# A change to a kernel

A Trainium2 kernel in raw Bass. Each change is traced through the code before it is run; then its result is given, and at the end why.

## The inputs

From the reference program:

~~~python
kernel_name = 'mk_hybrid_d1_jaxref_r8_7be352'
~~~

The reference program's inputs, by name, type and shape:

~~~text
L0_attn_a_x: float32 [2, 512, 256]
L0_attn_a_qkv: float32 [256, 768]
L0_attn_a_o_proj: float32 [256, 256]
L0_attn_a_gamma: float32 [256]
L0_attn_a_beta: float32 [256]
L0_attn_b_D_param: float32 [256]
L0_attn_b_log_dt: float32 [256]
L0_attn_b_A_real_log: float32 [256, 8]
L0_attn_b_A_imag: float32 [256, 8]
L0_attn_b_C_re: float32 [256, 8]
L0_attn_b_C_im: float32 [256, 8]
L0_ffn_gate_w: float32 [256, 768]
L0_ffn_up_w: float32 [256, 768]
L0_ffn_down_w: float32 [768, 256]
L0_ffn_gate_scale: float32 [768]
L0_ffn_up_scale: float32 [768]
L0_ffn_down_scale: float32 [256]
~~~

## The kernel

This version passes the check below. Parts that the changes do not touch are left out, as marked.

~~~python
from contextlib import ExitStack
import numpy as np
import concourse.bass as bass
from concourse import mybir
F32 = mybir.dt.float32
F16 = mybir.dt.float16
BF16 = mybir.dt.bfloat16
U32 = mybir.dt.uint32
I32 = mybir.dt.int32
ALU = mybir.AluOpType
ACT = mybir.ActivationFunctionType
AX_X = mybir.AxisListType.X
P = 128
EPS = 1e-5
MASKED = -3.0e38
WARM_UP = 14
WARM_BETWEEN = 8
ROUND = 1.5 * 2.0**23
FP8_LARGEST = 464.0
LOG2E = float(np.float32(np.log2(np.e)))
LN2_HI = 0.693145751953125
LN2_LO = float(np.log(2.0) - LN2_HI)
TWO_PI = [6.28125, 0.0019340515136718750, float(2 * np.pi - 6.28125 - 0.0019340515136718750)]
PI_BELOW = float(np.nextafter(np.float32(np.pi), np.float32(0)))
def hybrid_layer(nc, x, qkv, o_proj, gamma, beta, d_param, log_dt, a_real_log, a_imag, c_re, c_im,
                 gate_w, up_w, down_w, gate_scale, up_scale, down_scale, out):
    B, S, H = x.shape
    KEY = qkv.shape[1] // 3
    I = gate_w.shape[1]
    N = a_imag.shape[1]
    T = S // P
    C = H // P
    M = I // P
    K = B * T
    HN = C * N
    assert KEY == H and C == 2 and T == 4 and B == 2 and H * 2 == 512
    ctx = ExitStack()
    with ctx:
        def sb(name, shape, dt=F32):
            return ctx.enter_context(nc.sbuf_tensor(name, shape, dt))
        def sem(name):
            return ctx.enter_context(nc.semaphore(name))
# ... lines 43 to 47 left out
        x4 = x_in
        normed = sb("normed", [P, K, H])
        h_rows = sb("h_rows", [P, T, H])
        scaled_down = sb("scaled_down", [P, K, H])
# ... lines 52 to 72 left out
        down16 = sb("down16", [P, M, H], BF16)
        largest = sb("largest", [P, 4])
        beyond = sb("beyond", [P, 4])
        down_scale_all = sb("down_scale_all", [P, H])
# ... lines 77 to 97 left out
        bound = sb("bound", [P, 8, M])
        up_scales_fit = sb("up_scales_fit", [P, M])
        h_head = sb("h_head", [P, C, S], F16)
        h_tail = sb("h_tail", [P, C, S], F16)
        silu_table = sb("silu_table", [P, 1])
        gated = sb("gated", [P, 2, S])
        FUSED = 4
        fused = sb("fused", [P, FUSED, S])
        f_head = sb("f_head", [P, M, S], F16)
        f_tail = sb("f_tail", [P, M, S], F16)
        s4d_in = sb("s4d_in", [P, 4, HN])
        e_in = sb("e_in", [P, HN + C])
# ... lines 110 to 115 left out
        psum = ctx.enter_context(nc.psum_tensor("psum", [P, 8, 512], F32))
# ... lines 117 to 122 left out
        down_scale_loaded = sem("down_scale_loaded")
        taps_spread, taps_loaded, out_stored = sem("taps_spread"), sem("taps_loaded"), sem("out_stored")
        pool_step = sem("pool_step")
        ident_ready, consts_ready = sem("ident_ready"), sem("consts_ready")
# ... lines 127 to 151 left out
        gate_made, up_made, gated_ready = sem("gate_made"), sem("up_made"), sem("gated_ready")
        fused_ready, f_head_ready = sem("fused_ready"), sem("f_head_ready")
        f_tail_by_pool, f_tail_by_dve = sem("f_tail_by_pool"), sem("f_tail_by_dve")
        down_made, down_read = sem("down_made"), sem("down_read")
        x2_by_pool, x2_by_dve, x3_ready, lag_ready, x4_by_pool, x4_by_dve = sem("x2_by_pool"), sem("x2_by_dve"), sem("x3_ready"), sem("lag_ready"), sem("x4_by_pool"), sem("x4_by_dve")
        tanh_in, tanh_out, trig_in, trig_out, magnitude_ready, taps_ready = sem("tanh_in"), sem("tanh_out"), sem("trig_in"), sem("trig_out"), sem("magnitude_ready"), sem("taps_ready")
        POOL_TAILS = (1, 3, 4)
        DVE_TAILS = tuple(m for m in range(M) if m not in POOL_TAILS)
        BANK_WT, BANK_WQK, BANK_WVO, BANK_PARAMS, BANK_SCALES, BANK_NORMS = [4, 5, 3], 2, 3, 7, 4, 5
        BANK_Z = [[0, 1], [4, 5]]
        BANK_G = [[6, 7], [0, 1]]
        BANK_V = [[2, 3], [4, 5]]
        BANK_S, BANK_PT, BANK_O = [6, 7], [2, 3], [0, 1]
        raws = (gate_raw, up_raw, down_raw)
        I_ALL = slice(0, C * I)
        def flat(tensor):
            return tensor[:].rearrange("p c n -> p (c n)")
        lifted = (flat(x2)[:, I_ALL], flat(scaled_down)[:, I_ALL], flat(down_raw))
        BANK_H, BANK_GATE, BANK_UP, BANK_DOWN = [4, 5], [6, 2], [7, 3], [0, 1]
        x_tiles = x.rearrange("b (t p) h -> p (b t) h", p=P)
        out_tiles = out.rearrange("b (t p) h -> p (b t) h", p=P)
        tile_of = [(b, t) for b in range(B) for t in range(T)]
        block = ctx.enter_context(nc.Block())
        @block.sync
        def _(sp):
            def load_x(n):
                sp.dma_start(x_in[:, 2 * n:2 * n + 2, :], x_tiles[:, 2 * n:2 * n + 2, :]).then_inc(x_loaded[n], 16)
            def load_chunks(to, array, loaded):
                sp.dma_start(to, array.rearrange("(c p) n -> p c n", p=P)).then_inc(loaded, 16)
            def load_rows(to, vectors, loaded):
                at = 0
                for vector in vectors:
                    n = vector.shape[0] // P
                    sp.dma_start(to[at:at + n, :], vector.rearrange("(m p) -> m p", p=P)).then_inc(loaded, 16)
                    at += n
            load_x(0)
            load_chunks(qkv_sb[:, :, 0:KEY], qkv[:, 0:KEY], q_loaded)
            load_x(1)
            load_chunks(qkv_sb[:, :, KEY:2 * KEY], qkv[:, KEY:2 * KEY], k_loaded)
            load_rows(param_rows, (gamma, beta, log_dt, d_param), params_loaded)
            load_chunks(qkv_sb[:, :, 2 * KEY:], qkv[:, 2 * KEY:], v_loaded)
            load_x(2)
            load_x(3)
            load_chunks(wo_sb[:], o_proj, wo_loaded)
            load_rows(scale_rows, (gate_scale, up_scale), scales_loaded)
            load_chunks(gate_raw[:], gate_w, w_loaded[0])
            load_chunks(up_raw[:], up_w, w_loaded[1])
            load_chunks(down_raw[:], down_w, w_loaded[2])
            sp.dma_start(down_scale_all[:], down_scale.partition_broadcast(P)).then_inc(down_scale_loaded, 16)
            def store(tiles):
                sp.dma_start(out_tiles[:, tiles, :], x4[:, tiles, :]).then_inc(out_stored, 16)
            for k in (0, 2):
                sp.wait_ge(x4_by_pool, k + 2)
                store(slice(k, k + 2))
            for t in (0, 2):
                sp.wait_ge(x4_by_pool, T + t // 2 + 1)
                sp.wait_ge(x4_by_dve, t // 2 + 1)
                store(slice(T + t, T + t + 2))
            sp.wait_ge(out_stored, 16 * (K // 2))
        @block.gpsimd
        def _(pool):
            count = [0]
            def step(ins):
                count[0] += 1
                ins.then_inc(pool_step, 1)
                pool.wait_ge(pool_step, count[0])
            step(pool.memset(ident[:], 0.0))
            pool.affine_select(out=ident[:], in_=ident[:], compare_op=ALU.not_equal, fill=1.0, base=0,
                               pattern=[[-1, P]], channel_multiplier=1).then_inc(ident_ready, 1)
            step(pool.memset(neg_half[:], -0.5))
            def load_s4d(n, array, loaded):
                pool.dma_start(s4d_in[:, n, :].rearrange("p (c n) -> p c n", c=C),
                               array.rearrange("(c p) n -> p c n", p=P)).then_inc(loaded, 16)
            def inverse_std(n, k, count=1, twice=False, negative_mean=False):
                pool.wait_ge(stats_ready[n], k + count)
                factor, eps = (1.0 + EPS, EPS * EPS) if twice else (1.0, EPS)
                mark(pool.tensor_scalar(var_eps[:, n, k:k + count], mean_var[:, n, k:k + count, 1], factor, eps, ALU.mult, ALU.add))
                if negative_mean:
# ... lines 230 to 234 left out
                if not negative_mean:
                    return
                pool.wait_ge(rstd_ready[n], k + count)
                pool.tensor_tensor(neg_mean_rstd[:, n, k:k + count], mean_rstd[:, n, k:k + count],
                                   rstd[:, n, k:k + count], ALU.mult).then_inc(shift_ready[n], count)
            def mark(ins):
                count[0] += 1
                ins.then_inc(pool_step, 1)
            def settle():
                pool.wait_ge(pool_step, count[0])
            at = lambda n: s4d[:, n, 0:HN]
            omega, cr, ci, decay = s4d_in[:, 1, :], s4d_in[:, 2, :], s4d_in[:, 3, :], at(7)
            def product(n, left, right, op=ALU.mult):
                mark(pool.tensor_tensor(at(n), left, right, op))
# ... lines 249 to 270 left out
            def taps_middle():
                product(25, at(25), at(24), ALU.subtract)
                product(26, at(23), at(26), ALU.add)
                settle()
# ... lines 275 to 278 left out
                settle()
                product(32, at(31), at(30), ALU.subtract)
                product(34, at(33), at(34), ALU.add)
                settle()
# ... lines 283 to 290 left out
            def taps_end():
                parts = [s4d[:, n, 0:HN].rearrange("p (c n) -> p c n", c=C) for n in (33, 37)]
                width = N
                while width > 1:
                    width //= 2
                    for part in parts:
                        mark(pool.tensor_tensor(part[:, :, 0:width], part[:, :, 0:width], part[:, :, width:2 * width], ALU.add))
                    settle()
                mark(pool.tensor_scalar(s4d[:, 38, 0:C], parts[0][:, :, 0], 2.0, 1.0, ALU.mult, ALU.mult))
                settle()
                pool.tensor_tensor(taps[:, 0, :], s4d[:, 38, 0:C], d_params, ALU.add)
                pool.tensor_scalar(taps[:, 1, :], parts[1][:, :, 0], 2.0, 1.0, ALU.mult, ALU.mult).then_inc(taps_ready, 1)
            def constants():
                load_s4d(2, c_re, c_loaded)
                load_s4d(3, c_im, c_loaded)
                pool.memset(pos_half[:], 0.5)
                pool.memset(ones16[:], 1.0)
                pool.memset(ones[:], 1.0)
                step(pool.memset(mask[:], 0.0))
                pool.affine_select(out=mask[:], in_=mask[:], compare_op=ALU.is_ge, fill=MASKED, base=0,
                                   pattern=[[-1, P]], channel_multiplier=1)
                pool.tensor_copy(ident16[:], ident[:]).then_inc(consts_ready, 1)
            def x_plus_scales():
                step(pool.tensor_scalar(var_eps[:, 4, :], mean_var[:, 0, :, 1], EPS, 1.0, ALU.add, ALU.mult))
                step(pool.tensor_tensor(rstd[:, 4, :], var_eps[:, 4, :], neg_half[:], ALU.pow))
                pool.tensor_scalar(one_rstd[:], rstd[:, 4, :], 1.0, 1.0, ALU.add, ALU.mult)
                step(pool.tensor_tensor(mean_rstd[:, 0, :], mean_var[:, 0, :, 0], rstd[:, 4, :], ALU.mult))
                pool.tensor_scalar(neg_x_plus[:], mean_rstd[:, 0, :], -1.0, 1.0, ALU.mult,
                                   ALU.mult).then_inc(x_plus_scales_ready, 1)
            pieces = [slice(S * n, S * n + S) for n in range(C * I // S)]
            def round_weight(w, rounded, ready):
                pool.wait_ge(grid_ready, w + 1)
                for part in pieces:
                    mark(pool.tensor_tensor(lifted[w][:, part], flat(raws[w])[:, part], grid[w][:, part], ALU.add))
                settle()
                for part in pieces:
                    last = pool.tensor_tensor(flat(rounded)[:, part], lifted[w][:, part], grid[w][:, part], ALU.subtract)
                last.then_inc(ready, 1)
            def angle_squares():
                pool.wait_ge(trig_in, 1)
                mark(pool.tensor_tensor(at(27), decay, decay, ALU.mult))
                mark(pool.tensor_tensor(at(28), omega, omega, ALU.mult))
                pool.wait_ge(trig_out, 1)
                pool.tensor_scalar(at(15), at(10), -1.0, 1.0, ALU.mult, ALU.add)
                mark(pool.tensor_scalar(at(14), at(10), 2.0, 1.0, ALU.mult, ALU.mult))
                settle()
                pool.tensor_tensor(at(28), at(27), at(28), ALU.add).then_inc(angle_ready, 1)
# ... lines 338 to 360 left out
            def tail(n, m):
                pool.wait_ge(f_head_ready, M * n + m + 1)
                pool.tensor_tensor(f_tail[:, m, :], fused[:, m % FUSED, :], f_head[:, m, :],
                                   ALU.subtract).then_inc(f_tail_by_pool, 1)
            def residual(n, new, old, tiles, ready):
                for k in tiles:
                    pool.wait_ge(down_read, K * n + k + 1)
                    pool.tensor_tensor(new[:, k, :], scaled_down[:, k, :], old[:, k, :], ALU.add).then_inc(ready, 1)
            def lag_tap():
                pool.wait_ge(taps_loaded, 1)
                for t in range(T):
                    pool.wait_ge(z2_ready, t + 1)
                    mark(pool.tensor_tensor(x_lag[:, t, :], x_lag[:, t, :], taps_all[:, 1, :], ALU.mult))
            def add_lag(t):
                pool.tensor_tensor(x2_lag[:, t, :], x2[:, T + t, :], x_lag[:, t, :], ALU.add).then_inc(lag_ready, 1)
# ... lines 376 to 405 left out
        def _(act):
            def turned(w):
                act.wait_ge(w_turned_pe, w + 1)
                act.activation(w_turned[:, w, :, :].rearrange("p c n -> p (c n)"), psum[:, BANK_WT[w], :],
                               ACT.Copy).then_inc(w_turned_ready, 1)
            def xn_chunk(b):
                act.wait_ge(params_ready, 1)
                act.wait_ge(z_turned, C * b + 1)
                act.activation(xn_cols[:, b, 0, :], psum[:, BANK_Z[b][0], :], ACT.Identity, scale=gammas[:, 0:1],
                               bias=betas[:, 0:1]).then_inc(xn_by_act, 1)
            def g_part(b):
                act.wait_ge(g_made, C * b + 1)
                act.activation(g_cols[:, b, 0, :], psum[:, BANK_G[b][0], :], ACT.Copy,
                               scale=float(KEY) ** -0.5).then_inc(g_by_act, 1)
            def v_part(b):
                act.wait_ge(v_made, 2 * b + 1)
                act.activation(v_rows[:, b, 0:2, :].rearrange("p t n -> p (t n)"), psum[:, BANK_V[b][0], :],
                               ACT.Copy).then_inc(v_by_act, 1)
            act.dma_start(e_in[:, 0:HN].rearrange("p (c n) -> p c n", c=C),
                          a_real_log.rearrange("(c p) n -> p c n", p=P)).then_inc(a_loaded, 16)
# ... lines 426 to 433 left out
            act.wait_ge(wqk_made, 1)
            act.activation(wqk[:].rearrange("p c n -> p (c n)"), psum[:, BANK_WQK, :], ACT.Copy).then_inc(wqk_ready, 1)
            xn_chunk(0)
            turned(2)
# ... lines 438 to 442 left out
            act.wait_ge(wvo_made, 1)
            act.activation(wvo[:].rearrange("p c n -> p (c n)"), psum[:, BANK_WVO, :], ACT.Copy).then_inc(wvo_ready, 1)
            xn_chunk(1)
            act.wait_ge(trig_in, 1)
# ... lines 447 to 450 left out
            act.wait_ge(scales_turned, 1)
            act.activation(scales[:], psum[:, BANK_SCALES, 0:2 * M], ACT.Copy).then_inc(scales_ready, 1)
            def square_weights(w):
                act.wait_ge(w_loaded[w], 16)
                act.activation(square[w][:], flat(raws[w]), ACT.Square).then_inc(squares_ready, 1)
            def add_norm(k):
                act.wait_ge(x_plus_scales_ready, 1)
                act.activation(x_plus[:, k, :], x_in[:, k, :], ACT.Identity, scale=one_rstd[:, k:k + 1],
                               bias=neg_x_plus[:, k:k + 1]).then_inc(x_plus_ready, 1)
            def normalise(n, k, source):
                b, t = tile_of[k]
                act.wait_ge(shift_ready[n], k + 1 if n == 1 else 2 * b + t + 1)
                act.activation(h_rows[:, k % T, :], source[:, k, :], ACT.Identity, scale=rstd[:, n, k:k + 1],
                               bias=neg_mean_rstd[:, n, k:k + 1]).then_inc(h_ready[t // 2], 1)
            def exp_scores(k):
                W = P * (k % T + 1)
                act.wait_ge(max_ready, k + 1)
                if k >= 2:
                    act.wait_ge(probs_turned, k - 1)
                act.activation(probs[:, k % 2, 0:W], psum[:, BANK_S[k % 2], 0:W], ACT.Exp,
                               bias=neg_max[:, k:k + 1], accum_out=row_sum[:, k:k + 1]).then_inc(probs_ready, 1)
            def copy_probs(k):
                W = P * (k % T + 1)
                act.wait_ge(probs_turned, k + 1)
                if k >= 2:
                    act.wait_ge(attn_made, k - 1)
                act.activation(probs_cols[:, k % 2, 0:W], psum[:, BANK_PT[k % 2], 0:W],
                               ACT.Copy).then_inc(probs_cols_ready, 1)
            def copy_h(n):
                for c in range(C):
                    act.wait_ge(h_turned, C * n + c + 1)
                    act.activation(h_head[:, c, :], psum[:, BANK_H[c], :], ACT.Copy).then_inc(h_head_ready, 1)
            square_weights(0)
            exp_scores(0)
# ... lines 485 to 495 left out
                    add_norm(k + 2)
                if k >= 6:
                    normalise(1, 2 * (k - 6), x1)
                    normalise(1, 2 * (k - 6) + 1, x1)
            copy_probs(K - 1)
            copy_h(0)
            act.activation(silu_table[:], params[:, 0:1], ACT.Silu)
            def gate(n, m):
                act.wait_ge(gate_made, M * n + m + 1)
                act.activation(gated[:, m % 2, :], psum[:, BANK_GATE[m % 2], :], ACT.Silu,
                               scale=gate_scales[:, m:m + 1]).then_inc(gated_ready, 1)
            for n in range(2 * B):
                if n >= 1:
                    copy_h(n)
                gate(n, 0)
                for m in range(M):
                    if m + 1 < M:
                        gate(n, m + 1)
                    act.wait_ge(fused_ready, M * n + m + 1)
                    act.activation(f_head[:, m, :], fused[:, m % FUSED, :], ACT.Copy).then_inc(f_head_ready, 1)
                    if n == 0 and m == 0:
                        act.wait_ge(taps_spread, 1)
                        act.activation(taps_all[:].rearrange("p k h -> p (k h)"), psum[:, BANK_DOWN[1], :],
                                       ACT.Copy).then_inc(taps_loaded, 1)
                    if n == 0 and m in (1, 2):
                        for k in range(T + 2 * (m - 1), T + 2 * m):
                            normalise(1, k, x1)
                    if n == 1 and m == 2:
                        for t in range(T):
                            act.wait_ge(shift_ready[2], t + 1)
                            act.activation(x_lag[:, t, :], x2[:, t, :], ACT.Identity, scale=rstd[:, 2, t:t + 1],
                                           bias=neg_mean_rstd[:, 2, t:t + 1]).then_inc(z2_ready, 1)
                    if n in (1, 2) and m == 3:
                        for k in range(T * (n - 1), T * (n - 1) + 2):
                            normalise(3, k, x3)
        @block.vector
        def _(dve):
            count = [0]
            def step(ins):
                count[0] += 1
                ins.then_inc(dve_step, 1)
                dve.wait_ge(dve_step, count[0])
            def mark(ins):
                count[0] += 1
                ins.then_inc(dve_step, 1)
            def settle():
                dve.wait_ge(dve_step, count[0])
            def tile_stats(n, tiles, source):
                for k in tiles:
                    mark(dve.bn_stats(stats[:, n, k, :], source[:, k, :]))
                settle()
                for k in tiles:
                    dve.bn_aggr(mean_var[:, n, k, :], stats[:, n, k, :]).then_inc(stats_ready[n], 1)
            def normalise(tiles):
                for k in tiles:
                    dve.wait_ge(rstd_ready[0], k + 1)
                    dve.tensor_scalar(normed[:, k, :], x_in[:, k, :], mean_var[:, 0, k, 0:1], rstd[:, 0, k:k + 1],
                                      ALU.subtract, ALU.mult).then_inc(z_ready, 1)
            def first_stats(k):
                dve.wait_ge(x_loaded[k // 2], 16)
                tile_stats(0, [k, k + 1], x_in)
            def xn_chunk(b):
                dve.wait_ge(params_ready, 1)
                dve.wait_ge(z_turned, C * b + 2)
                dve.tensor_scalar(xn_cols[:, b, 1, :], psum[:, BANK_Z[b][1], :], gammas[:, 1:2], betas[:, 1:2],
                                  ALU.mult, ALU.add).then_inc(xn_by_dve, 1)
            def g_chunk(b):
                dve.wait_ge(g_made, C * b + 2)
                dve.tensor_scalar(g_cols[:, b, 1, :], psum[:, BANK_G[b][1], :], float(KEY) ** -0.5, None,
                                  ALU.mult).then_inc(g_by_dve, 1)
            def v_half(b):
                dve.wait_ge(v_made, 2 * b + 2)
                dve.tensor_copy(v_rows[:, b, 2:4, :].rearrange("p t n -> p (t n)"),
                                psum[:, BANK_V[b][1], :]).then_inc(v_by_dve, 1)
            W2 = HN + C
            st = lambda n, w=HN: s4d[:, n, 0:w]
            def exp_reduce():
                dve.wait_ge(a_loaded, 32)
                step(dve.tensor_scalar(st(0, W2), e_in[:], LOG2E, ROUND, ALU.mult, ALU.add))
                step(dve.tensor_scalar(st(0, W2), st(0, W2), -ROUND, None, ALU.add))
                step(dve.scalar_tensor_tensor(out=st(1, W2), in0=st(0, W2), scalar=-LN2_HI, in1=e_in[:], op0=ALU.mult, op1=ALU.add))
                step(dve.scalar_tensor_tensor(out=st(2, W2), in0=st(0, W2), scalar=-LN2_LO, in1=st(1, W2), op0=ALU.mult, op1=ALU.add))
                step(dve.tensor_scalar(st(4, W2), st(0, W2), -127.0, 128.0, ALU.max, ALU.min))
                dve.tensor_scalar(two_k[:], st(4, W2), 127.0, 2.0**23, ALU.add, ALU.mult).then_inc(tanh_in, 1)
            def exp_finish():
                dve.wait_ge(tanh_in, 1)
                dve.wait_ge(tanh_out, 1)
                step(dve.tensor_scalar(st(4, W2), st(3, W2), -1.0, 1.0, ALU.mult, ALU.add))
                step(dve.reciprocal(st(5, W2), st(4, W2)))
                step(dve.scalar_tensor_tensor(out=st(6, W2), in0=st(3, W2), scalar=1.0, in1=st(5, W2), op0=ALU.add, op1=ALU.mult))
                step(dve.tensor_tensor(st(7, W2), st(6, W2), two_k[:].bitcast(F32), ALU.mult))
            def exp_times_dt():
                dve.wait_ge(omega_loaded, 16)
                for c in range(C):
                    dt = s4d[:, 7, HN + c:HN + c + 1]
                    cs = slice(N * c, N * c + N)
                    dve.tensor_scalar(s4d[:, 8, cs], s4d[:, 7, cs], dt, -1.0, ALU.mult, ALU.mult)
                    mark(dve.tensor_scalar(s4d[:, 13, cs], s4d_in[:, 1, cs], dt, None, ALU.mult))
                settle()
            def reduce_angle():
                step(dve.tensor_scalar(st(14), st(13), 1.0 / (2.0 * np.pi), ROUND, ALU.mult, ALU.add))
                step(dve.tensor_scalar(st(14), st(14), -ROUND, None, ALU.add))
                for part in TWO_PI:
                    step(dve.scalar_tensor_tensor(out=st(13), in0=st(14), scalar=-part, in1=st(13), op0=ALU.mult, op1=ALU.add))
                dve.tensor_scalar(st(9), st(13), -PI_BELOW, PI_BELOW, ALU.max, ALU.min).then_inc(trig_in, 1)
            def magnitude():
                dve.wait_ge(angle_ready, 1)
                dve.reciprocal(st(16), st(15))
                dve.reciprocal(st(29), st(28)).then_inc(magnitude_ready, 1)
            def weight_grid(w):
                dve.wait_ge(w_loaded[w], 16)
                step(dve.tensor_scalar(grid[w][:].bitcast(U32), flat(raws[w]).bitcast(U32), 0x7F800000, None, ALU.bitwise_and))
                dve.tensor_scalar(grid[w][:], grid[w][:], 2.0**-6, 1.5 * 2.0**20, ALU.max, ALU.mult).then_inc(grid_ready, 1)
            halves = [slice(M * H // 2 * n, M * H // 2 * (n + 1)) for n in range(2)]
            def lift_down():
                dve.wait_ge(grid_ready, 3)
                for part in halves:
                    mark(dve.tensor_tensor(flat(down_raw)[:, part], flat(down_raw)[:, part], grid[2][:, part], ALU.add))
            def lower_down():
                settle()
                for part in halves:
                    last = dve.tensor_tensor(flat(down_q)[:, part], flat(down_raw)[:, part], grid[2][:, part], ALU.subtract)
                last.then_inc(down_rounded, 1)
            def largest_weight(w):
                rounded = (gate16, up16, down_q)[w]
                mark(dve.tensor_reduce(largest[:, w:w + 1], flat(rounded), AX_X, ALU.max, apply_absolute_value=True))
            def mark_beyond():
                settle()
                step(dve.tensor_reduce(largest[:, 3:4], largest[:, 0:3], AX_X, ALU.max))
                dve.tensor_scalar(beyond[:, 0:1], largest[:, 3:4], FP8_LARGEST, None, ALU.is_gt).then_inc(beyond_ready, 1)
            def void_beyond():
                dve.wait_ge(beyond_summed, 1)
                dve.tensor_scalar(beyond[:, 1:2], psum[:, BANK_H[0], 0:1], 0.0, 3e38, ALU.is_gt,
                                  ALU.mult).then_inc(beyond_read, 1)
                dve.wait_ge(beyond_read, 1)
                step(dve.tensor_scalar(beyond[:, 2:3], beyond[:, 1:2], 3e38, None, ALU.mult))
                step(dve.tensor_tensor(beyond[:, 3:4], beyond[:, 2:3], beyond[:, 2:3], ALU.subtract))
                step(dve.tensor_scalar(down_scale_all[:], down_scale_all[:], beyond[:, 3:4], None, ALU.add))
            def read_norms():
                dve.wait_ge(norms_made, 1)
                mark(dve.tensor_scalar(bound[:, 0, :], psum[:, BANK_NORMS, 0:M], 2.26, 5e-4, ALU.mult, ALU.add))
                dve.tensor_scalar(bound[:, 1, :], psum[:, BANK_NORMS, M:2 * M], 2.26, 5e-4, ALU.mult,
                                  ALU.add).then_inc(norms_read, 1)
            def bound_gate_up():
                dve.wait_ge(norms_read, 1)
                dve.wait_ge(scales_ready, 1)
                mark(dve.tensor_tensor(bound[:, 2, :], gate_scales, up_scales, ALU.mult))
                settle()
                mark(dve.tensor_tensor(bound[:, 2, :], bound[:, 2, :], bound[:, 2, :], ALU.mult))
                mark(dve.tensor_tensor(bound[:, 1, :], bound[:, 1, :], bound[:, 0, :], ALU.mult))
                settle()
                dve.scalar_tensor_tensor(out=bound[:, 3, :], in0=bound[:, 1, :], scalar=65536.0, in1=bound[:, 2, :],
                                         op0=ALU.mult, op1=ALU.mult).then_inc(bound_squared, 1)
            def fit_powers():
                dve.wait_ge(bound_ready, 1)
                step(dve.tensor_scalar(bound[:, 5, :].bitcast(U32), bound[:, 4, :].bitcast(U32), 0x7F800000, None, ALU.bitwise_and))
                step(dve.tensor_scalar(bound[:, 6, :], bound[:, 5, :], 2.0**-80, 2.0**-14, ALU.max, ALU.mult))
                step(dve.reciprocal(bound[:, 7, :], bound[:, 6, :]))
                dve.tensor_tensor(up_scales_fit[:], up_scales, bound[:, 7, :], ALU.mult).then_inc(fit_ready, 1)
            def h_tails(n):
                for c in range(C):
                    dve.wait_ge(h_head_ready, C * n + c + 1)
                    dve.tensor_tensor(h_tail[:, c, :], psum[:, BANK_H[c], :], h_head[:, c, :],
                                      ALU.subtract).then_inc(h_tail_ready, 1)
            def row_max(k):
                dve.wait_ge(scores_made, k + 1)
                dve.tensor_reduce(neg_max[:, k:k + 1], psum[:, BANK_S[k % 2], 0:P * (k % T + 1)], AX_X, ALU.max,
                                  negate=True).then_inc(max_ready, 1)
            def attention_out(k):
                dve.wait_ge(probs_ready, k + 1)
                step(dve.reciprocal(inv_sum[:, k:k + 1], row_sum[:, k:k + 1]))
                dve.wait_ge(attn_made, k + 1)
                dve.wait_ge(x_plus_ready, k + 1)
                dve.scalar_tensor_tensor(out=x1[:, k, :], in0=psum[:, BANK_O[k % 2], 0:H], scalar=inv_sum[:, k:k + 1],
                                         in1=x_plus[:, k, :], op0=ALU.mult, op1=ALU.add).then_inc(x1_ready, 1)
                dve.wait_ge(x1_ready, k + 1)
                tile_stats(1, [k], x1)
# ... lines 673 to 677 left out
            dve.wait_ge(params_turned, 1)
            dve.tensor_copy(params[:], psum[:, BANK_PARAMS, 0:4 * C]).then_inc(params_ready, 1)
            exp_finish()
            xn_chunk(0)
# ... lines 682 to 696 left out
            dve.wait_ge(gate_up_ready, 1)
            largest_weight(0)
            magnitude()
            v_half(1)
            for k in range(2, K):
                row_max(k)
                if k == 5:
                    read_norms()
                    bound_gate_up()
                if k == K - 1:
                    fit_powers()
                attention_out(k - 2)
            attention_out(K - 2)
            h_tails(0)
            attention_out(K - 1)
            dve.wait_ge(down_scale_loaded, 16)
            def ffn_scale(j):
                k, t = j % K, j % T
                dve.wait_ge(down_made, j // 2 + 1)
                dve.tensor_tensor(scaled_down[:, k, :], psum[:, BANK_DOWN[t // 2], H * (t % 2):H * (t % 2) + H],
                                  down_scale_all[:], ALU.mult).then_inc(down_read, 1)
            def x2_stats(tiles):
                b, t = tile_of[tiles[0]]
                dve.wait_ge(x2_by_pool, 3 * b + (1 if t == 0 else 3))
                dve.wait_ge(x2_by_dve, b + 1)
                tile_stats(2, tiles, x2)
            def x3_stats(tiles):
                dve.wait_ge(x3_ready, tiles[-1] + 1)
                tile_stats(3, tiles, x3)
            def add_x1(k):
                dve.wait_ge(down_read, k + 1)
                dve.tensor_tensor(x2[:, k, :], scaled_down[:, k, :], x1[:, k, :], ALU.add).then_inc(x2_by_dve, 1)
            def s4d_begin(tiles):
                dve.wait_ge(taps_loaded, 1)
                for k in tiles:
                    mark(dve.scalar_tensor_tensor(out=normed[:, k, :], in0=x2[:, k, :], scalar=mean_var[:, 2, k, 0:1],
                                                  in1=taps_all[:, 0, :], op0=ALU.subtract, op1=ALU.mult))
            def s4d_end(tiles):
                settle()
                for k in tiles:
                    b, t = tile_of[k]
                    dve.wait_ge(rstd_ready[2], k + 1)
                    if b:
                        dve.wait_ge(lag_ready, t + 1)
                    dve.scalar_tensor_tensor(out=x3[:, k, :], in0=normed[:, k, :], scalar=rstd[:, 2, k:k + 1],
                                             in1=x2_lag[:, t, :] if b else x2[:, k, :], op0=ALU.mult,
                                             op1=ALU.add).then_inc(x3_ready, 1)
            def norm_rows(k):
                dve.wait_ge(rstd_ready[3], k + 1)
                dve.tensor_scalar(h_rows[:, k % T, :], x3[:, k, :], mean_var[:, 3, k, 0:1], rstd[:, 3, k:k + 1],
                                  ALU.subtract, ALU.mult).then_inc(h_ready[1], 1)
            def fuse(n, m):
                i = M * n + m
                dve.wait_ge(gated_ready, i + 1)
                dve.wait_ge(up_made, i + 1)
                if i >= FUSED and (m - FUSED) % M in POOL_TAILS:
                    dve.wait_ge(f_tail_by_pool, len(POOL_TAILS) * ((i - FUSED) // M) + POOL_TAILS.index((m - FUSED) % M) + 1)
                dve.scalar_tensor_tensor(out=fused[:, m % FUSED, :], in0=psum[:, BANK_UP[m % 2], :],
                                         scalar=up_scales_fit[:, m:m + 1], in1=gated[:, m % 2, :],
                                         op0=ALU.mult, op1=ALU.mult).then_inc(fused_ready, 1)
            def tail(n, m):
                dve.wait_ge(f_head_ready, M * n + m + 1)
                dve.tensor_tensor(f_tail[:, m, :], fused[:, m % FUSED, :], f_head[:, m, :],
                                  ALU.subtract).then_inc(f_tail_by_dve, 1)
            for n in range(2 * B):
                if n >= 1:
                    h_tails(n)
                    for j in range(T * (n - 1), T * n):
                        ffn_scale(j)
                if n in (1, 2):
                    tiles = list(range(T * (n - 1), T * n))
                    first, second = tiles[:2], tiles[2:]
                    add_x1(tiles[1])
                    x2_stats(first)
                    fuse(n, 0)
                    x2_stats(second)
                    fuse(n, 1)
                    tail(n, 0)
                    s4d_begin(first)
                    s4d_end(first)
                    fuse(n, 2)
                    x3_stats(first)
# ... lines 779 to 789 left out
                    tail(n, 5)
                else:
                    for m in range(M):
                        fuse(n, m)
                        if m in DVE_TAILS:
                            tail(n, m)
                        if n == 0 and m == 1:
                            dve.wait_ge(gate_up_ready, 2)
                            largest_weight(1)
                        if n == 0 and m == 3:
                            dve.wait_ge(down_rounded, 1)
                            largest_weight(2)
                    if n == 0:
                        mark_beyond()
            def add_x3(t):
                k = T + t
                dve.wait_ge(down_read, K + k + 1)
                dve.tensor_tensor(x4[:, k, :], scaled_down[:, k, :], x3[:, k, :], ALU.add).then_inc(x4_by_dve, 1)
            for t in (1, 3):
                ffn_scale(3 * T + t - 1)
                ffn_scale(3 * T + t)
                add_x3(t)
        @block.tensor
        def _(pe):
            def column(bank, start, width):
                return psum[:, bank, start:start + width]
            pe.wait_ge(ident_ready, 1)
            def warm_up(times):
                for n in range(times):
                    pe.transpose(column(BANK_NORMS, 0, P), ident[:], ident[:])
            warm_up(WARM_UP)
            def turn_w(w, loaded):
                pe.wait_ge(loaded, 16)
                for kc in range(C):
                    for c in range(C):
                        last = pe.transpose(column(BANK_WT[w], kc * H + c * P, P),
                                            qkv_sb[:, c, w * KEY + kc * P:w * KEY + kc * P + P], ident[:])
                last.then_inc(w_turned_pe, 1)
            def fold(bank, left, right):
                for c in range(C):
                    for kc in range(C):
                        last = pe.matmul(column(bank, c * H, H), w_turned[:, left, kc, c * P:c * P + P], right(kc),
                                         start=(kc == 0), stop=(kc == C - 1))
                return last
            def turn_z(b, tiles=range(T)):
                for t in tiles:
                    pe.wait_ge(z_by_act if b else z_ready, t + 1)
                    for c in range(C):
                        turned = pe.transpose(column(BANK_Z[b][c], t * P, P), normed[:, T * b + t, c * P:c * P + P], ident[:])
                        if t == T - 1:
                            turned.then_inc(z_turned, 1)
            def make_g(b):
                pe.wait_ge(xn_by_act, b + 1)
                pe.wait_ge(xn_by_dve, b + 1)
                for j in range(C):
                    for c in range(C):
                        last = pe.matmul(column(BANK_G[b][j], 0, S), wqk[:, c, j * P:j * P + P], xn_cols[:, b, c, :],
                                         start=(c == 0), stop=(c == C - 1))
                    last.then_inc(g_made, 1)
            def make_v(b):
                for t in range(T):
                    for c in range(C):
                        last = pe.matmul(column(BANK_V[b][t // 2], H * (t % 2), H), xn_cols[:, b, c, t * P:t * P + P],
                                         wvo[:, c, :], start=(c == 0), stop=(c == C - 1))
                    if t % 2:
                        last.then_inc(v_made, 1)
            turn_w(0, q_loaded)
            warm_up(WARM_BETWEEN)
            turn_w(1, k_loaded)
            pe.wait_ge(params_loaded, 64)
            pe.transpose(column(BANK_PARAMS, 0, 4 * C), param_rows[:], ident[0:4 * C, 0:4 * C]).then_inc(params_turned, 1)
            turn_z(0, (0, 1))
            pe.wait_ge(w_turned_ready, 2)
# ... lines 863 to 871 left out
            def scores(k):
# ... lines 873 to 882 left out
                W = P * (i + 1)
                for j in range(C):
                    pe.matmul(column(BANK_S[k % 2], 0, W), g_cols[:, b, j, i * P:i * P + P], xn_cols[:, b, j, 0:W],
                              start=(j == 0), stop=(j == C - 1))
                pe.matmul(column(BANK_S[k % 2], i * P, P), ident16[:], mask[:], start=False, stop=True,
                          skip_group_check=True).then_inc(scores_made, 1)
            def turn_probs(k):
                pe.wait_ge(probs_ready, k + 1)
                if k == 0:
                    pe.wait_ge(v_by_act, 1)
                    pe.wait_ge(v_by_dve, 1)
                if k >= 2:
                    pe.wait_ge(probs_cols_ready, k - 1)
                for t in range(k % T + 1):
                    last = pe.transpose(column(BANK_PT[k % 2], t * P, P), probs[:, k % 2, t * P:t * P + P], ident[:])
                last.then_inc(probs_turned, 1)
            def attend(k):
                b, i = tile_of[k]
                pe.wait_ge(probs_cols_ready, k + 1)
                if k == T:
                    pe.wait_ge(v_by_act, 2)
                    pe.wait_ge(v_by_dve, 2)
                if k >= 2:
                    pe.wait_ge(x1_ready, k - 1)
                for t in range(i + 1):
                    last = pe.matmul(column(BANK_O[k % 2], 0, H), probs_cols[:, k % 2, t * P:t * P + P],
                                     v_rows[:, b, t, :], start=(t == 0), stop=(t == i))
                last.then_inc(attn_made, 1)
            def channel_norms():
                pe.wait_ge(squares_ready, 2)
                pe.wait_ge(v_by_dve, 2)
                for w in range(2):
                    for m in range(M):
                        for c in range(C):
                            last = pe.matmul(column(BANK_NORMS, M * w + m, 1), square[w][:, c * I + m * P:c * I + m * P + P],
                                             ones16[:, 0:1], start=(c == 0), stop=(c == C - 1))
                last.then_inc(norms_made, 1)
            def turn_h(n, half, first=False):
                pe.wait_ge(h_ready[half], n * 2 + 2)
                if not first:
                    pe.wait_ge(h_tail_ready, n * C)
                for c in range(C):
                    for t in (2 * half, 2 * half + 1):
                        last = pe.transpose(column(BANK_H[c], t * P, P), h_rows[:, t, c * P:c * P + P], ident[:])
                    if half == 1:
                        last.then_inc(h_turned, 1)
            turn_z(1)
            pe.wait_ge(wvo_ready, 1)
# ... lines 931 to 933 left out
            pe.wait_ge(xn_by_act, 2)
            pe.transpose(column(BANK_SCALES, 0, 2 * M), scale_rows[:], ident[0:2 * M, 0:2 * M]).then_inc(scales_turned, 1)
            make_g(1)
            scores(1)
# ... lines 938 to 946 left out
            pe.wait_ge(norms_read, 1)
            turn_h(0, 0, first=True)
            turn_probs(K - 1)
            attend(K - 2)
            turn_h(0, 1, first=True)
            attend(K - 1)
            pe.wait_ge(gate_up_ready, 2)
            def gate_up(n, m):
                for w, banks, made, read in ((gate16, BANK_GATE, gate_made, gated_ready), (up16, BANK_UP, up_made, fused_ready)):
                    if m >= 2:
                        pe.wait_ge(read, n * M + (m - 1))
                    for part, ready in ((h_head, h_head_ready), (h_tail, h_tail_ready)):
                        for c in range(C):
                            if m == 0 and w is gate16:
                                pe.wait_ge(ready, n * C + (c + 1))
                            last = pe.matmul(column(banks[m % 2], 0, S), w[:, c, m * P:m * P + P], part[:, c, :],
                                             start=(part is h_head and c == 0), stop=(part is h_tail and c == C - 1))
                    last.then_inc(made, 1)
            def down(n, m):
                if m in POOL_TAILS:
                    pe.wait_ge(f_tail_by_pool, n * len(POOL_TAILS) + (POOL_TAILS.index(m) + 1))
                else:
                    pe.wait_ge(f_tail_by_dve, n * len(DVE_TAILS) + (DVE_TAILS.index(m) + 1))
                pe.wait_ge(down_ready, m + 1)
                if n == 0 and m == 0:
                    pe.wait_ge(taps_loaded, 1)
                for t in range(T):
                    for part in (f_head, f_tail):
                        last = pe.matmul(column(BANK_DOWN[t // 2], H * (t % 2), H), part[:, m, t * P:t * P + P],
                                         down16[:, m, :], start=(m == 0 and t % 2 == 0 and part is f_head),
                                         stop=(m == M - 1 and part is f_tail), skip_group_check=True)
                    if m == M - 1 and t % 2:
                        last.then_inc(down_made, 1)
            def spread_taps():
                pe.wait_ge(taps_ready, 1)
                pe.wait_ge(x1_ready, K)
                for k in range(2):
                    for c in range(C):
                        last = pe.matmul(column(BANK_DOWN[1], k * H + c * P, P), taps[:, k, c:c + 1].to_broadcast([P, P]),
                                         ident[:], start=True, stop=True)
                last.then_inc(taps_spread, 1)
            LAG = 3
            def ffn_pass(n):
                for m in range(M):
                    gate_up(n, m)
                    if n == 0 and m == 1:
                        spread_taps()
                    if n == 2 and m == 1:
                        pe.wait_ge(beyond_ready, 1)
                        pe.matmul(column(BANK_H[0], 0, 1), ones[:], beyond[:, 0:1], start=True,
                                  stop=True).then_inc(beyond_summed, 1)
                    if m >= LAG:
                        down(n, m - LAG)
            for n in range(2 * B):
                ffn_pass(n)
                if n == 2 * B - 1:
                    break
                if n == 2:
                    pe.wait_ge(beyond_read, 1)
                turn_h(n + 1, 0)
                down(n, M - 3)
                turn_h(n + 1, 1)
                down(n, M - 2)
                down(n, M - 1)
            for m in range(M - LAG, M):
                down(2 * B - 1, m)
_INS = ['x', 'qkv', 'o_proj', 'gamma', 'beta', 'd_param', 'log_dt', 'a_real_log', 'a_imag', 'c_re', 'c_im',
        'gate_w', 'up_w', 'down_w', 'gate_scale', 'up_scale', 'down_scale']
def kernel(L0_attn_a_x, L0_attn_a_qkv, L0_attn_a_o_proj, L0_attn_a_gamma, L0_attn_a_beta, L0_attn_b_D_param,
           L0_attn_b_log_dt, L0_attn_b_A_real_log, L0_attn_b_A_imag, L0_attn_b_C_re, L0_attn_b_C_im, L0_ffn_gate_w,
           L0_ffn_up_w, L0_ffn_down_w, L0_ffn_gate_scale, L0_ffn_up_scale, L0_ffn_down_scale):
    import concourse.bacc as bacc
    from concourse.bass_utils import run_bass_kernel_spmd
    given = (L0_attn_a_x, L0_attn_a_qkv, L0_attn_a_o_proj, L0_attn_a_gamma, L0_attn_a_beta, L0_attn_b_D_param,
             L0_attn_b_log_dt, L0_attn_b_A_real_log, L0_attn_b_A_imag, L0_attn_b_C_re, L0_attn_b_C_im, L0_ffn_gate_w,
             L0_ffn_up_w, L0_ffn_down_w, L0_ffn_gate_scale, L0_ffn_up_scale, L0_ffn_down_scale)
    nc = bacc.Bacc("TRN2", target_bir_lowering=False, num_devices=1)
    arrays, aps = {}, []
    for name, value in zip(_INS, given):
        array = np.ascontiguousarray(value)
        arrays[f"in_{name}"] = array
        aps.append(nc.dram_tensor(f"in_{name}", array.shape, mybir.dt.from_np(array.dtype), kind="ExternalInput").ap())
    out = nc.dram_tensor("out", arrays["in_x"].shape, F32, kind="ExternalOutput").ap()
    hybrid_layer(nc, *aps, out)
    result = run_bass_kernel_spmd(nc, [arrays], core_ids=[0])
    return result.results[0]["out"]
~~~

## The check

Each version is built for the chip and then run in the instruction-level simulator with its race detector on. The run must end, and the outputs must be finite and agree with the reference within bounds. A version can fail by a data race, a semaphore race, a deadlock, NaN or inf, wrong values, a read of memory that it has not written, or a refusal by the build. The simulator fills memory that was never written with NaN and refuses most reads of bytes that still belong to an earlier tile. The race detector takes semaphore waits and drains, with what follows from them, as order. Queue order serves between TensorE's matmuls and transposes, except in the row-tile case below; on another engine it does not order a compute instruction's write after an earlier compute instruction's read, whatever the distance. It also counts as data races, when nothing orders them, two engines on one PSUM bank and 32-partition quadrant, reads included; two matmuls from different row tiles of one tiling mode into one bank and quadrant; and two Pool instructions in which different Q7 cores both read or both write the same 16 partitions, the cores being counted from each operand's start partition. A wait on an engine's compute instruction covers its earlier compute instructions. Most reads of SBUF or PSUM bytes last written under another tensor's name are refused, padding included.

## Change 1, to the kernel above

~~~diff
--- before.py
+++ after.py
@@ -171,6 +171,14 @@
         x_tiles = x.rearrange("b (t p) h -> p (b t) h", p=P)
         out_tiles = out.rearrange("b (t p) h -> p (b t) h", p=P)
         tile_of = [(b, t) for b in range(B) for t in range(T)]
+        BANK_LAST = BANK_DOWN + BANK_H
+        def down_columns(n, t):
+            if n == 2 * B - 1:
+                return psum[:, BANK_LAST[t], 0:H]
+            return psum[:, BANK_DOWN[t // 2], H * (t % 2):H * (t % 2) + H]
+        HALVES = (slice(0, S // 2), slice(S // 2, S))
+        def parts_of(n, m):
+            return enumerate(HALVES) if n == 2 * B - 1 and m == M - 1 else [(0, slice(0, S))]
         block = ctx.enter_context(nc.Block())
         @block.sync
         def _(sp):
@@ -203,11 +211,12 @@
             for k in (0, 2):
                 sp.wait_ge(x4_by_pool, k + 2)
                 store(slice(k, k + 2))
-            for t in (0, 2):
-                sp.wait_ge(x4_by_pool, T + t // 2 + 1)
-                sp.wait_ge(x4_by_dve, t // 2 + 1)
-                store(slice(T + t, T + t + 2))
-            sp.wait_ge(out_stored, 16 * (K // 2))
+            sp.wait_ge(x4_by_pool, T + 1)
+            sp.wait_ge(x4_by_dve, 1)
+            store(slice(T, T + 2))
+            sp.wait_ge(x4_by_pool, T + 2)
+            store(slice(T + 2, T + 3))
+            sp.wait_ge(out_stored, 16 * (K // 2 + 1))
         @block.gpsimd
         def _(pool):
             count = [0]
@@ -511,8 +520,9 @@
                 for m in range(M):
                     if m + 1 < M:
                         gate(n, m + 1)
-                    act.wait_ge(fused_ready, M * n + m + 1)
-                    act.activation(f_head[:, m, :], fused[:, m % FUSED, :], ACT.Copy).then_inc(f_head_ready, 1)
+                    for part, cols in parts_of(n, m):
+                        act.wait_ge(fused_ready, M * n + m + part + 1)
+                        act.activation(f_head[:, m, cols], fused[:, m % FUSED, cols], ACT.Copy).then_inc(f_head_ready, 1)
                     if n == 0 and m == 0:
                         act.wait_ge(taps_spread, 1)
                         act.activation(taps_all[:].rearrange("p k h -> p (k h)"), psum[:, BANK_DOWN[1], :],
@@ -528,6 +538,8 @@
                     if n in (1, 2) and m == 3:
                         for k in range(T * (n - 1), T * (n - 1) + 2):
                             normalise(3, k, x3)
+            act.wait_ge(x4_by_dve, 2)
+            act.dma_start(out_tiles[:, K - 1, :], x4[:, K - 1, :]).then_inc(out_stored, 16)
         @block.vector
         def _(dve):
             count = [0]
@@ -712,9 +724,8 @@
             dve.wait_ge(down_scale_loaded, 16)
             def ffn_scale(j):
                 k, t = j % K, j % T
-                dve.wait_ge(down_made, j // 2 + 1)
-                dve.tensor_tensor(scaled_down[:, k, :], psum[:, BANK_DOWN[t // 2], H * (t % 2):H * (t % 2) + H],
-                                  down_scale_all[:], ALU.mult).then_inc(down_read, 1)
+                dve.wait_ge(down_made, j // 2 + 1 if j < 3 * T else 3 * T // 2 + j % T + 1)
+                dve.tensor_tensor(scaled_down[:, k, :], down_columns(j // T, t), down_scale_all[:], ALU.mult).then_inc(down_read, 1)
             def x2_stats(tiles):
                 b, t = tile_of[tiles[0]]
                 dve.wait_ge(x2_by_pool, 3 * b + (1 if t == 0 else 3))
@@ -751,13 +762,15 @@
                 dve.wait_ge(up_made, i + 1)
                 if i >= FUSED and (m - FUSED) % M in POOL_TAILS:
                     dve.wait_ge(f_tail_by_pool, len(POOL_TAILS) * ((i - FUSED) // M) + POOL_TAILS.index((m - FUSED) % M) + 1)
-                dve.scalar_tensor_tensor(out=fused[:, m % FUSED, :], in0=psum[:, BANK_UP[m % 2], :],
-                                         scalar=up_scales_fit[:, m:m + 1], in1=gated[:, m % 2, :],
-                                         op0=ALU.mult, op1=ALU.mult).then_inc(fused_ready, 1)
+                for _, cols in parts_of(n, m):
+                    dve.scalar_tensor_tensor(out=fused[:, m % FUSED, cols], in0=psum[:, BANK_UP[m % 2], cols],
+                                             scalar=up_scales_fit[:, m:m + 1], in1=gated[:, m % 2, cols],
+                                             op0=ALU.mult, op1=ALU.mult).then_inc(fused_ready, 1)
             def tail(n, m):
-                dve.wait_ge(f_head_ready, M * n + m + 1)
-                dve.tensor_tensor(f_tail[:, m, :], fused[:, m % FUSED, :], f_head[:, m, :],
-                                  ALU.subtract).then_inc(f_tail_by_dve, 1)
+                for part, cols in parts_of(n, m):
+                    dve.wait_ge(f_head_ready, M * n + m + part + 1)
+                    dve.tensor_tensor(f_tail[:, m, cols], fused[:, m % FUSED, cols], f_head[:, m, cols],
+                                      ALU.subtract).then_inc(f_tail_by_dve, 1)
             for n in range(2 * B):
                 if n >= 1:
                     h_tails(n)
@@ -805,10 +818,12 @@
                 k = T + t
                 dve.wait_ge(down_read, K + k + 1)
                 dve.tensor_tensor(x4[:, k, :], scaled_down[:, k, :], x3[:, k, :], ALU.add).then_inc(x4_by_dve, 1)
-            for t in (1, 3):
-                ffn_scale(3 * T + t - 1)
+            for t in (0, 1):
                 ffn_scale(3 * T + t)
-                add_x3(t)
+            add_x3(1)
+            for t in (2, 3):
+                ffn_scale(3 * T + t)
+            add_x3(3)
         @block.tensor
         def _(pe):
             def column(bank, start, width):
@@ -962,20 +977,21 @@
                             last = pe.matmul(column(banks[m % 2], 0, S), w[:, c, m * P:m * P + P], part[:, c, :],
                                              start=(part is h_head and c == 0), stop=(part is h_tail and c == C - 1))
                     last.then_inc(made, 1)
-            def down(n, m):
+            def down(n, m, tiles=range(T)):
+                later = 1 if n == 2 * B - 1 and m == M - 1 and tiles[0] >= T // 2 else 0
                 if m in POOL_TAILS:
                     pe.wait_ge(f_tail_by_pool, n * len(POOL_TAILS) + (POOL_TAILS.index(m) + 1))
                 else:
-                    pe.wait_ge(f_tail_by_dve, n * len(DVE_TAILS) + (DVE_TAILS.index(m) + 1))
+                    pe.wait_ge(f_tail_by_dve, n * len(DVE_TAILS) + (DVE_TAILS.index(m) + 1 + later))
                 pe.wait_ge(down_ready, m + 1)
                 if n == 0 and m == 0:
                     pe.wait_ge(taps_loaded, 1)
-                for t in range(T):
+                for t in tiles:
                     for part in (f_head, f_tail):
-                        last = pe.matmul(column(BANK_DOWN[t // 2], H * (t % 2), H), part[:, m, t * P:t * P + P],
-                                         down16[:, m, :], start=(m == 0 and t % 2 == 0 and part is f_head),
+                        last = pe.matmul(down_columns(n, t), part[:, m, t * P:t * P + P], down16[:, m, :],
+                                         start=(m == 0 and (t % 2 == 0 or n == 2 * B - 1) and part is f_head),
                                          stop=(m == M - 1 and part is f_tail), skip_group_check=True)
-                    if m == M - 1 and t % 2:
+                    if m == M - 1 and (t % 2 or n == 2 * B - 1):
                         last.then_inc(down_made, 1)
             def spread_taps():
                 pe.wait_ge(taps_ready, 1)
@@ -1008,8 +1024,10 @@
                 turn_h(n + 1, 1)
                 down(n, M - 2)
                 down(n, M - 1)
-            for m in range(M - LAG, M):
-                down(2 * B - 1, m)
+            down(2 * B - 1, M - 3)
+            for t in range(T):
+                for m in (M - 2, M - 1):
+                    down(2 * B - 1, m, (t,))
 _INS = ['x', 'qkv', 'o_proj', 'gamma', 'beta', 'd_param', 'log_dt', 'a_real_log', 'a_imag', 'c_re', 'c_im',
         'gate_w', 'up_w', 'down_w', 'gate_scale', 'up_scale', 'down_scale']
 def kernel(L0_attn_a_x, L0_attn_a_qkv, L0_attn_a_o_proj, L0_attn_a_gamma, L0_attn_a_beta, L0_attn_b_D_param,
~~~

### Trace

1. The hunks in order:
   - New helpers: `BANK_LAST` = [0,1]+[4,5] = [0,1,4,5], `down_columns`, `HALVES` (0:256, 256:512) and `parts_of`.
   - SP: the last four tiles go out as `slice(4,6)` and `slice(6,7)`, with a final wait of 16*5.
   - ACT: the `f_head` copy loops over parts.
   - ACT: a new DMA of tile 7 after the loops, waiting on `x4_by_dve` 2.
   - DVE `ffn_scale`: new `down_made` counts, and its source comes from `down_columns`.
   - DVE `fuse` and `tail`: split by parts.
   - DVE ending: order is 12, 13, `add_x3(1)`, 14, 15, `add_x3(3)`.
   - PE `down`: `tiles` argument, `later`, start flag and `down_made` changed.
   - PE ending: tile-major for m = M-2, M-1.

2. Constants. `tail(n, 5)` closes a middle pass, and six `down` calls cover a pass, so M = 6. With B = 2 there are passes 0..3. POOL_TAILS = (1,3,4) and DVE_TAILS = (0,2,5). T = 4, K = 8, S = 512, H = 256. The split happens only at n = 3, m = 5, and 5 is a DVE tail, so the Pool's `tail` never meets a split tile. The names used by the helpers (`BANK_DOWN`, `BANK_H`) are bound above them. `enumerate(HALVES)` is created afresh at each call, so it is not exhausted by an earlier engine.

3. Does `fused_ready` still agree? Passes 0..2 give 18; in pass 3, m = 0..4 give 19..23, and m = 5 gives 24 and 25. ACT waits `M * n + m + part + 1` = 18+5+0+1 = 24, then 25. The PE reader `pe.wait_ge(read, n * M + (m - 1))` peaks at 22. Nothing later in the program counts past the extra increment.

4. `f_head_ready`: 23 after m = 4, then 24 and 25. DVE `tail(3,5)` waits 24 and 25. The Pool's largest wait is m = 4, 18+4+1 = 23. For part 0 the DVE subtract reads `fused[:, 1, 0:256]` and `f_head[:, 5, 0:256]`. Both are finished, since 24 follows ACT's copy, which waited for that fuse half. DVE issues both fuses before either tail, so ACT's wait for 25 cannot cycle.

5. Slot reuse at i = 23: `fused` slot 5 % 4 = 1 held m = 1. `(m - FUSED) % M` = 1 is a Pool tail, and the wait is 3*((23-4)//6)+0+1 = 10, the Pool's tail of pass 3, m = 1. That tail itself waited on ACT's `f_head` of m = 1, so both readers are done before either half is written. The wait stands ahead of the part loop.

6. `f_tail_by_dve`: passes 0..2 give 9; pass 3 gives 10 (m=0), 11 (m=2), 12 and 13 (m=5 halves). `down(3,5,(0,))` and `(1,)` have `tiles[0]` below 2, so later = 0 and the wait is 9+2+1 = 12; tiles 2 and 3 wait 13. Tiles 0,1 read columns 0:256, tiles 2,3 read 256:512, matching the halves. `f_tail` half 0 done implies its `f_head` half done. `down(3,4,(t,))` waits on the Pool count 9+3 = 12, which is the final Pool tail.

7. Overwriting f_head[5] and f_tail[5] while the PE still reads them from pass 2? ACT's copy sits behind `gate_made` of pass 3, and DVE's fuse behind `up_made`. Both PE increments come after `down(2,5)` in PE order, and a wait on an engine's compute instruction covers its earlier compute instructions. The halves are inside that order.

8. Are banks 4 and 5 free when pass 3 writes them? `down(3,0)` is reached at m = 3. Before it `gate_up(3,0)` waited `h_head_ready` 7, 8 and `h_tail_ready` 7, 8. Those are ACT's `copy_h(3)` and DVE's `h_tails(3)`, the last readers of banks 4 and 5. The `beyond` column in bank 4 belongs to pass 2; its read is closed by `pe.wait_ge(beyond_read, 1)` before `turn_h(3, 0)`. No `turn_h` follows in pass 3, because the loop breaks. GATE uses 6, 2 and UP 7, 3, so the four banks are disjoint from those in flight.

9. Banks 0 and 1 at `down(3,0)`: DVE runs `ffn_scale(8..11)` before `fuse(3,0)` and `tail(3,0)`, and `down(3,0)` waits for count 10, that tail. The pass 2 reads are therefore finished.

10. Start flags. For n = 3, m = 0 every tile starts with its `f_head` matmul. The Trainium skill's PSUM page says that a first matmul clears the whole 2 KiB bank's bits on the quadrants written; two tiles' open groups in one bank, each with its own start, would lose sums. Here tile t owns bank `BANK_LAST[t]`, so four starts touch four different banks. The transposes that left bits set in 4 and 5 are cleared. Later matmuls (m = 1..5, head and tail) accumulate. Each tile receives m = 0..3 from the full calls, then 4 and 5 from the tile loop: six channels, none twice. For passes 0..2 the expressions reduce to the old ones.

11. `down_made`: two per pass, 6 after pass 2. In pass 3 the condition `t % 2 or n == 3` gives 7, 8, 9, 10. `ffn_scale(12..15)` waits 6 + t + 1 = 7..10, while j = 11 waits 6. When DVE reads bank 0 for tile 0, PE is writing bank 1; then 1 against 4, then 4 against 5. Is there a PSUM bank conflict? A bank is read only after its last matmul, and the PE never returns to it. Operands are [P, 256] fp32, one PSUM input per DVE instruction, which is legal.

12. `down_read`: one per `ffn_scale`, in order 13, 14, 15, 16. `add_x3(1)` has k = 5 and waits 8+5+1 = 14, and `ffn_scale(13)` is that increment. `add_x3(3)` waits 16. The Pool's `residual` formula gives 13 and 15 for k = 4, 6; its calls are left out, and the untouched `x4_by_pool` waits (T+1, T+2) retain their meaning.

13. Stores. SP waits Pool 5 and DVE 1: tiles 4 and 5 written. Pool 6: tile 6. ACT waits DVE 2: tile 7. The destinations are disjoint slices, and x4 is `x_in` under one name. The ACT line stands at function level after the loop, so it is issued once, after all ACT work; nothing waits on ACT afterwards except SP's final count.

14. `out_stored` now has increments from two issuing engines. The Trainium skill's DMA page warns that two DMAs sharing a semaphore can meet an intermediate count early. SP stores four times, ACT once: 5*16 = 80, and the only wait is 16*(8//2+1) = 80, the total. No subset of the increments reaches it. A plain DMA from ACT is HWDGE, as the earlier `act.dma_start` also is.

15. Weighing: all counts close, no cycle is visible, and the split halves line up with tile columns. The riskiest new access is the PE writing banks 4 and 5 in pass 3; `pe.wait_ge(ready, n * C + (c + 1))` on both head and tail semaphores closes it. The remaining uncertainty is the mixed-queue semaphore and the omitted calls. The forecast is a pass.

Verdict before the run: it passes the check (chance of passing: 90 in 100).

### Result

The version passed the check. It also gave the right result on a Trainium2 chip.

## Why change 1 passed

A near version failed with a data race:

~~~text
PsumBankConflict: PSUM bank conflict (core 0): DVE READ(psum) and the earlier PE WRITE(psum) both use PSUM bank 0, partitions 0-31, and nothing orders them: the earlier instruction is PE instruction #585 and engine DVE is only synchronized with PE instructions through #583.
Prior Instruction I-1891 :  PE Matmult out=[dt.float32@psum_set+256:[[4096, 128], [1, 256]]] in=[dt.bfloat16@down16_set+1280:[[1536, 128], [1, 256]], dt.float16@f_tail_set+2688:[[3072, 128], [1, 128]]] start_tensor_calc=False stop_tensor_calc=True tile_size=(128, 128) tile_position=(0, 0)  update:S[down_made]++1
[cut]
~~~

From that version to this one:

~~~diff
--- before.py
+++ after.py
@@ -172,4 +172,9 @@
         out_tiles = out.rearrange("b (t p) h -> p (b t) h", p=P)
         tile_of = [(b, t) for b in range(B) for t in range(T)]
+        BANK_LAST = BANK_DOWN + BANK_H
+        def down_columns(n, t):
+            if n == 2 * B - 1:
+                return psum[:, BANK_LAST[t], 0:H]
+            return psum[:, BANK_DOWN[t // 2], H * (t % 2):H * (t % 2) + H]
         HALVES = (slice(0, S // 2), slice(S // 2, S))
         def parts_of(n, m):
@@ -721,6 +726,5 @@
                 k, t = j % K, j % T
                 dve.wait_ge(down_made, j // 2 + 1 if j < 3 * T else 3 * T // 2 + j % T + 1)
-                dve.tensor_tensor(scaled_down[:, k, :], psum[:, BANK_DOWN[t // 2], H * (t % 2):H * (t % 2) + H],
-                                  down_scale_all[:], ALU.mult).then_inc(down_read, 1)
+                dve.tensor_tensor(scaled_down[:, k, :], down_columns(j // T, t), down_scale_all[:], ALU.mult).then_inc(down_read, 1)
             def x2_stats(tiles):
                 b, t = tile_of[tiles[0]]
@@ -985,6 +989,6 @@
                 for t in tiles:
                     for part in (f_head, f_tail):
-                        last = pe.matmul(column(BANK_DOWN[t // 2], H * (t % 2), H), part[:, m, t * P:t * P + P],
-                                         down16[:, m, :], start=(m == 0 and t % 2 == 0 and part is f_head),
+                        last = pe.matmul(down_columns(n, t), part[:, m, t * P:t * P + P], down16[:, m, :],
+                                         start=(m == 0 and (t % 2 == 0 or n == 2 * B - 1) and part is f_head),
                                          stop=(m == M - 1 and part is f_tail), skip_group_check=True)
                     if m == M - 1 and (t % 2 or n == 2 * B - 1):
@@ -1022,7 +1026,7 @@
                 down(n, M - 1)
             down(2 * B - 1, M - 3)
-            for tiles in ((0, 1), (2,), (3,)):
+            for t in range(T):
                 for m in (M - 2, M - 1):
-                    down(2 * B - 1, m, tiles)
+                    down(2 * B - 1, m, (t,))
 _INS = ['x', 'qkv', 'o_proj', 'gamma', 'beta', 'd_param', 'log_dt', 'a_real_log', 'a_imag', 'c_re', 'c_im',
         'gate_w', 'up_w', 'down_w', 'gate_scale', 'up_scale', 'down_scale']
~~~

The easiest place to break is the last pass, where DVE scales one tile while PE still accumulates the next. `down_made` now rises after each tile, so `ffn_scale(12)` starts at 7, as soon as tile 0 is finished. What keeps this right is `return psum[:, BANK_LAST[t], 0:H]`: tiles 0 to 3 use banks 0, 1, 4 and 5, so PE's next tile is in another bank. `start=(m == 0 and (t % 2 == 0 or n == 2 * B - 1) and part is f_head)` opens each of those banks.

The near version had the same per-tile increments but kept `BANK_DOWN[t // 2]`, with tiles 0 and 1 in bank 0. The message names PE #585 writing `psum_set+256` from `f_tail_set+2688`: 2688 = 5*512+128, so m = 5, tile 1. DVE was ordered only through #583, likely tile 0's last matmul. The reader is likely `ffn_scale(12)`; the message does not print it.

The deciding rule, from the message and the Trainium skill's PSUM page, is that PE and DVE may not be on one bank and quadrant unordered, even at disjoint columns. Tile-major order with the old banks (not run) would leave the same pair. Banks 4 and 5 are free by pass 3: `gate_up(3, 0)` waits for counts 7 and 8 of `h_head_ready` and `h_tail_ready`.

The trace in hindsight. The forecast was right. Step 11 decided it: waits 7 to 10, one tile per bank, and PE never returning to a bank that DVE reads. Steps 8 and 10 support it with the reuse of banks 4 and 5 and the four start flags.

Step 1 is false where it says "the last four tiles go out as `slice(4,6)` and `slice(6,7)`": those slices hold three tiles, 4, 5 and 6, and ACT stores tile 7, as step 13 counts. The other counts hold on recounting.

The pass settles, for the checker, step 15's doubts about the mixed-queue semaphore and the omitted calls. Step 12 rested partly on left-out Pool `residual` calls. The printed chip result is also right.

To carry over. When a completion count is made finer so that VectorE can read one finished tile while TensorE computes the next, check that the two tiles lie in different PSUM banks. Then check that each newly used bank is free and has its own start matmul.
